# A change to a kernel

A Trainium2 kernel in raw Bass. Each change is traced through the code before it is run; then its result is given, and at the end why.

## The inputs

From the reference program:

~~~python
kernel_name = 'mk_metaformer_d2_conv_nhwc128_3f5a04'
~~~

The reference program's inputs, by name, type and shape:

~~~text
x: float32 [32, 56, 56, 128]
L0_conv_rpb_table: float32 [169, 4]
L0_conv_w_qkv: float32 [384, 128]
L0_conv_w_proj: float32 [128, 128]
L0_conv_b_proj: float32 [128]
L0_ffn_router_w: float32 [128, 8]
L0_ffn_router_b: float32 [8]
L0_ffn_expert_w: float32 [8, 128, 128]
L0_ffn_expert_b: float32 [8, 128]
L1_conv_Wf: float32 [128, 260]
L1_conv_bf: float32 [260]
L1_conv_k0: float32 [3, 3, 1, 128]
L1_conv_k1: float32 [5, 5, 1, 128]
L1_conv_k2: float32 [7, 7, 1, 128]
L1_conv_Wh: float32 [128, 128]
L1_conv_bh: float32 [128]
L1_conv_gamma: float32 [128]
L1_conv_beta: float32 [128]
L1_conv_Wp: float32 [128, 128]
L1_conv_bp: float32 [128]
L1_ffn_W: float32 [128, 128]
L1_ffn_V: float32 [128, 128]
L1_ffn_gamma: float32 [128]
L1_ffn_beta: float32 [128]
~~~

## The kernel

This version passes the check below. Parts that the changes do not touch are left out, as marked.

~~~python
from contextlib import ExitStack
import concourse.bass as bass
from concourse import mybir
F32 = mybir.dt.float32
ALU = mybir.AluOpType
ACT = mybir.ActivationFunctionType
AX = mybir.AxisListType
P = 128
C = 128
IMG = 56
PIX = IMG * IMG
WS = 7
SHIFT = 3
WTOK = WS * WS
HEADS = 4
HD = C // HEADS
EXPERTS = 8
TAPS = (3, 5, 7)
BANK = 512
MANY = 1 << 20
class Step:
# ... lines 22 to 28 left out
    def val(self, scale=1, plus=0):
        return self.loop * (self.unroll * scale) + (self.off * scale + plus)
    def slot(self, n):
        assert self.unroll % n == 0
        return self.off % n
    def turn(self, n, scale=1, plus=0):
        return self.loop * (self.unroll // n * scale) + (self.off // n * scale + plus)
def run_steps(eng, count, unroll, step, ahead=3):
    rounds = (count - 1 - ahead) // unroll
    if rounds < 3:
        for n in range(count):
            step(Step(0, unroll, n), n, n - count)
        return
    for n in range(unroll):
        step(Step(0, unroll, n), n, n - count)
    with eng.Fori(1, rounds) as it:
        for u in range(unroll):
            step(Step(it, unroll, u), MANY, -MANY)
    for n in range(rounds * unroll, count):
        step(Step(0, unroll, n), n, n - count)
def hold(eng, sem, value, ticks):
    eng.wait_ge(sem, value)
    eng.sem_inc(ticks, 1)
class Stage:
    def __init__(self, nc, name):
        self.nc, self.name, self.ctx, self.used = nc, name, ExitStack(), []
    def sb(self, name, shape):
        return self.ctx.enter_context(self.nc.sbuf_tensor(f"{self.name}_{name}", shape, F32))
    def ps(self, name, shape):
        return self.ctx.enter_context(self.nc.psum_tensor(f"{self.name}_{name}", shape, F32))
    def sem(self, name):
        self.used.append(self.ctx.enter_context(self.nc.semaphore(f"{self.name}_{name}")))
        return self.used[-1]
    def sems(self, name, n):
        return [self.sem(f"{name}{i}") for i in range(n)]
# ... lines 64 to 72 left out
def dram(ap, offset, dims):
    return bass.AP(ap.tensor, offset, [list(d) for d in dims])
def row_to_all(ap, n, offset=0):
    return dram(ap, offset, [(0, P), (1, n)])
def attention_stage(nc, B, x_win, w_qkv_t, w_proj_t, b_proj, rpb_rev, shift_mask, ident, x1):
    N = B * 8
    PAIRS, W = 4, 8
    SCALE = float(HD) ** -0.5
    EPS = 1e-6
    U = 8
    S = Stage(nc, "att")
    with S.ctx:
        idn = S.sb("idn", [P, P])
# ... lines 86 to 92 left out
        xin = S.sb("xin", [P, 8, PAIRS, C])
        stat = S.sb("stat", [P, 4, PAIRS, 6])
        mv = S.sb("mv", [P, 4, PAIRS, 2])
        rstd = S.sb("rstd", [P, 4, PAIRS])
        xn = S.sb("xn", [P, 4, PAIRS, C])
# ... lines 98 to 102 left out
        pr = S.sb("pr", [P, PAIRS * HEADS, 64])
# ... lines 104 to 113 left out
        const_in = S.sem("const_in")
        ticks = S.sem("ticks")
# ... lines 116 to 120 left out
        x_in = S.sems("x_in", 8)
# ... lines 122 to 125 left out
        centred = S.sem("centred")
# ... lines 127 to 129 left out
        xT_out, q_out, k_out, v_out = (S.sem(f"{n}_out") for n in ("xT", "q", "k", "v"))
# ... lines 131 to 147 left out
        def _(sp):
# ... lines 149 to 162 left out
            def load(n):
                s = n.slot(8)
                for odd in range(2):
                    src = dram(x_win, n.val(W * WTOK * C, odd * WTOK * C),
                               [(C, WTOK), (2 * WTOK * C, PAIRS), (1, C)])
                    sp.dma_start(xin[odd * 64:odd * 64 + WTOK, s, :, :], src).then_inc(x_in[s], 16)
            def step(n, first, last):
                if first == 0:
                    for k in range(6):
                        load(n + k)
                if last < -6:
                    if first >= 2:
                        hold(sp, x1_ready, n.val(1, -1), ticks)
                    load(n + 6)
                hold(sp, x1_ready, n.val(1, 1), ticks)
                for pair in range(PAIRS):
                    for odd in range(2):
                        off = n.val(WS * IMG * C, (2 * pair + odd) * WS * C)
                        sp.dma_start(dram(x1, off, [(IMG * C, WS), (C, WS), (1, C)]),
                                     x1s[odd * 64:odd * 64 + WTOK, n.slot(2), pair, :]).then_inc(x1_out[n.slot(2)], 16)
# ... lines 183 to 210 left out
            def step(n, first, last):
                if first == 0:
                    norm(n)
                    norm(n + 1)
                if last < -2:
                    if first >= 2:
                        pool.wait_ge(xT_out, n.val(1, -1))
                        pool.sem_inc(ticks, 1)
                    norm(n + 2)
# ... lines 220 to 268 left out
        def _(dve):
# ... lines 270 to 273 left out
            dve.wait_ge(const_in, 80)
            dve.wait_ge(rel_in, 32)
            for kind in range(2):
                for h in range(HEADS):
                    dve.tensor_tensor(bias[:, kind, h, :].rearrange("p (q j) -> p q j", j=WTOK),
                                      mask[:, kind, :].rearrange("p (q j) -> p q j", j=WTOK),
                                      relb[:, h, :].unsqueeze(1).to_broadcast([P, PAIRS, WTOK]),
                                      ALU.add).then_inc(bias_built, 1)
            def layer_stats(n):
                a, s = n.slot(4), n.slot(8)
                dve.wait_ge(x_in[s], n.turn(8, 32, 32))
                for t in range(PAIRS):
                    dve.bn_stats(stat[:, a, t, :], xin[:, s, t, :]).then_inc(stats_part, 1)
# ... lines 287 to 290 left out
            def softmax_front(n, kind):
                dve.wait_ge(scored, n.val(1, 1))
                dve.tensor_tensor(sc[:].rearrange("p (q h) j -> p h q j", h=HEADS)[:, :, :, 0:WTOK],
                                  psc[:, :, 0:PAIRS * WTOK].rearrange("p h (q j) -> p h q j", j=WTOK),
                                  bias[:, kind, :, :].rearrange("p h (q j) -> p h q j", j=WTOK), ALU.add).then_inc(biased, 1)
                dve.wait_ge(biased, n.val(1, 1))
                dve.tensor_reduce(mx[:], sc[:, :, 0:WTOK], AX.X, ALU.max).then_inc(maxed, 1)
                dve.wait_ge(maxed, n.val(1, 1))
                dve.tensor_tensor(sc[:, :, 0:WTOK], sc[:, :, 0:WTOK],
                                  mx[:].unsqueeze(2).to_broadcast([P, HEADS * PAIRS, WTOK]),
                                  ALU.subtract).then_inc(shifted, 1)
            def softmax_back(n):
                dve.wait_ge(exped, n.val(1, 1))
                dve.tensor_reduce(sm[:], pr[:, :, 0:WTOK], AX.X, ALU.add).then_inc(summed, 1)
                dve.wait_ge(summed, n.val(1, 1))
                dve.reciprocal(rs[:], sm[:]).then_inc(inverted, 1)
                dve.wait_ge(inverted, n.val(1, 1))
                dve.tensor_tensor(pr[:, :, 0:WTOK], pr[:, :, 0:WTOK],
                                  rs[:].unsqueeze(2).to_broadcast([P, HEADS * PAIRS, WTOK]),
                                  ALU.mult).then_inc(probs, 1)
            def residual(n, first):
                dve.wait_ge(projected, n.val(1, 1))
                dve.wait_ge(bproj_added, n.val(1, 1))
                if first >= 2:
                    dve.wait_ge(x1_out[n.slot(2)], n.turn(2, 16 * W))
                dve.tensor_tensor(x1s[:, n.slot(2), :, :].rearrange("p q c -> p (q c)"), pb[:, 1, :],
                                  xin[:, n.slot(8), :, :].rearrange("p q c -> p (q c)"), ALU.add).then_inc(x1_ready, 1)
            dve.wait_ge(bias_built, 2 * HEADS)
            def step(n, first, last):
                kind = n.slot(8) == 7
                if first == 0:
                    for k in range(3):
                        layer_stats(n + k)
                softmax_front(n, int(kind))
                if last < -3:
                    if first >= 1:
                        dve.wait_ge(normed, n.val())
                        dve.sem_inc(ticks, 1)
                    layer_stats(n + 3)
                softmax_back(n)
                if first >= 1:
                    residual(n - 1, first - 1)
                if last == -1:
                    residual(n, first)
            run_steps(dve, N, U, step)
        @block.tensor
        def _(pe):
            pe.wait_ge(const_in, 80)
            pe.wait_ge(zeroed_v, 2)
            pe.wait_ge(zeroed_p, 11)
            def turn(n, first):
                pe.wait_ge(normed, n.val(1, 1))
                if first >= 1:
                    pe.wait_ge(k_out, n.val())
                for t in range(PAIRS):
                    ins = pe.transpose(pf[:, 0, t * P:(t + 1) * P], xn[:, n.slot(4), t, :], idn[:])
                ins.then_inc(f0_full, 1)
            def qk(n, first):
                pe.wait_ge(xT_out, n.val(1, 1))
# ... lines 350 to 373 left out
            def turn_probs(n, first):
# ... lines 375 to 377 left out
                for half in range(2):
                    if half == 1 and first >= 1:
                        hold(pe, x1_ready, n.val(), ticks)
                    for pair in range(PAIRS):
                        at = pair * HEADS + 2 * half
# ... lines 383 to 404 left out
            def step(n, first, last):
                if first == 0:
                    turn(n, 0)
                    qk(n, 0)
                    values(n)
                if last < -1:
                    turn(n + 1, 1)
# ... lines 412 to 424 left out
                    attend(n)
                    project(n)
            run_steps(pe, N, U, step)
def expert_stage(nc, B, x1, router_w, router_b, expert_w, expert_b, erank, ident, x2):
    T = 7
    GROUP = T * P
    N = B * PIX // GROUP
# ... lines 432 to 458 stand in the diff
        one = S.sb("one", [P, 2, T, E])
# ... lines 460 to 471 stand in the diff
        paired = S.sb("paired", [P, 2, 2, C])
        others = S.sb("others", [P, 2, C])
        px = S.ps("px", [P, 2, BANK])
        pr = S.ps("pr", [P, BANK])
        pe_out = S.ps("pe_out", [P, 2, 2, BANK])
# ... lines 477 to 525 stand in the diff
                    hold(pool, normed_act, n.val(1, -1), ticks)
                hold(pool, stats, n.val(1, 1), ticks)
                pool.tensor_scalar(rstd[:, a, :], mv[:, a, :, 1], EPS, None, ALU.add).then_inc(eps_added, 1)
                pool.wait_ge(eps_added, n.val(1, 1))
                pool.tensor_tensor(rstd[:, a, :], rstd[:, a, :], halfneg[:], ALU.pow).then_inc(rstd_done, 1)
            def norm(n, t):
# ... lines 532 to 538 stand in the diff
                hold(pool, scaled_ready, n.val(T, t + 1), ticks)
                pool.tensor_tensor(paired[:, b, :, :], scaled[:, b, 0:2, :], scaled[:, b, 2:4, :], ALU.add)\
                    .then_inc(paired_ready, 1)
            def join(n, t, first):
                b = (n.off * T + t) % 2
                if first >= 1 or t >= 2:
                    hold(pool, mixed, n.val(T, t - 1), ticks)
                pool.wait_ge(paired_ready, n.val(T, t + 1))
                pool.tensor_tensor(others[:, b, :], paired[:, b, 0, :], paired[:, b, 1, :], ALU.add)\
                    .then_inc(others_ready, 1)
            def step(n, first, last):
                if first == 0:
                    for k in range(2):
                        scale(n + k, k)
                        for t in range(TP):
                            norm(n + k, t)
                for t in range(T):
                    pair(n, t, first)
                    if 1 <= t <= TP and last < -2:
                        norm(n + 2, t - 1)
                    join(n, t, first)
                    if t == 0 and last < -2:
                        scale(n + 2, first + 2)
                        hold(pool, turned[1], n.val(1, 1), ticks)
            run_steps(pool, N, U, step, 4)
        @block.scalar
# ... lines 565 to 571 stand in the diff
            def norm(n):
# ... lines 573 to 588 stand in the diff
                    act.wait_ge(paired_ready, n.val(T, t - 1))
                    act.sem_inc(ticks, 1)
                act.wait_ge(expert_done, n.val(T, t + 1))
                for e in range(4):
                    g = gate[:, n.slot(2), t, 4 + e:5 + e]
                    ins = act.activation(scaled[:, b, e, :], pe_out[:, b, 1, e * C:(e + 1) * C], ACT.Identity, scale=g)
# ... lines 595 to 624 stand in the diff
                a = n.slot(2)
                hold(dve, rstd_done, n.val(1, 1), ticks)
                dve.scalar_tensor_tensor(out=nmean[:, a, TP:T], in0=mv[:, a, TP:T, 0], scalar=-1.0, in1=rstd[:, a, TP:T],
                                         op0=ALU.mult, op1=ALU.mult).then_inc(nmean_done, 1)
            def layer_stats_end(n):
                a = n.slot(2)
                hold(dve, stats_part, n.val(T, T), ticks)
                for t in range(T):
                    ins = dve.bn_aggr(mv[:, a, t, :], stat[:, a, t, :])
                ins.then_inc(stats, 1)
            ranks = rank[:].unsqueeze(1).to_broadcast([P, T, E])
            def wide(x):
                return x.unsqueeze(2).to_broadcast([P, T, E])
# ... lines 638 to 675 stand in the diff
            def route_between(n, t, place, more):
# ... lines 677 to 698 stand in the diff
                if first >= 1 or t >= 2:
                    hold(dve, joined, n.val(T, t - 1), ticks)
# ... lines 701 to 709 stand in the diff
                route_between(n, t, 2, more)
                hold(dve, mixing, n.val(T * MIX, MIX * t + 1), ticks)
                gated(n, t, 3, odd[:, b, :])
                route_between(n, t, 3, more)
                if first >= 1 or t >= 1:
                    add_others(n, t - 1)
                route_between(n, t, 4, more)
                hold(dve, mixing, n.val(T * MIX, MIX * t + 2), ticks)
                gated(n, t, 2, acc[:, n.slot(3), t, :])
                route_between(n, t, 5, more)
            def tile_of(n, t):
                m, u = (n, t) if t >= 0 else (n - 1, T - 1)
                return acc[:, m.slot(3), u, :], (n.off * T + t) % 2
            def add_odd(n, t):
                a, b = tile_of(n, t)
                hold(dve, mixing, n.val(T * MIX, MIX * (t + 1)), ticks)
                dve.tensor_tensor(a, a, odd[:, b, :], ALU.add).then_inc(joined, 1)
            def add_others(n, t):
# ... lines 728 to 730 left out
                dve.tensor_tensor(a, a, others[:, b, :], ALU.add).then_inc(mixed, 1)
            def step(n, first, last):
                if first == 0:
                    for k in range(3):
                        if k >= 1:
                            negate(n + k - 1)
                        if k == 2:
                            hold(dve, normed, n.val(TP, TP), ticks)
                        layer_stats(n + k, 0, T)
# ... lines 740 to 746 stand in the diff
                    if last < -2 and t == 2:
                        negate(n + 2)
                    if last < -3 and t == 5:
                        hold(dve, normed, n.val(TP, 2 * TP), ticks)
# ... lines 751 to 759 stand in the diff
                    layer_stats_end(n + 3)
# ... lines 761 to 773 stand in the diff
            def logits(n, first):
                pe.wait_ge(xT_out[1], n.val(1, 1))
                if first >= 1:
                    pe.wait_ge(routing, n.val(ROUTE_OPS))
# ... lines 778 to 796 stand in the diff
                    hold(pe, mixing, n.val(T * 4, 4 * (t - 1)), ticks)
                    hold(pe, scaled_ready, n.val(T, t - 1), ticks)
                for half in range(2):
                    ins = pe.matmul(pe_out[:, b, half, :], xnT[:, n.slot(2), t, :],
                                    we[:, half * 4:half * 4 + 4, :].rearrange("d e c -> d (e c)"), start=True, stop=True)
                ins.then_inc(expert_done, 1)
            def step(n, first, last):
# ... lines 804 to 811 stand in the diff
                        if t == 0:
# ... lines 813 to 822 stand in the diff
GROUPS = C // QUAD
ODD = IMG // 2 + 1
EVEN = IMG // 2
BLOCKS = (2, 3, 5)
FURTHEST = (64, 128, 256)
G_LEN = tuple(P - 1 + P * b for b in BLOCKS)
G_OFF = (0, G_LEN[0], G_LEN[0] + G_LEN[1])
# ... lines 830 to 834 left out
def load_rolled(eng, dst, pitch, src, n, rows, sem):
    for half in range(2):
        for row, tile, tiles in rows[half]:
            for col, w0, ws in COLS:
                p0 = half * pitch + w0
                eng.dma_start(dst[p0:p0 + ws, tile:tile + tiles, :],
                              dram(src, n.val(PIX * C, (row * IMG + col) * C),
                                   [(C, ws), (2 * IMG * C, tiles), (1, C)])).then_inc(sem, 16)
def focal_input_stage(nc, B, x2, Wf, bf, edge_mask, ident, q, c0, gates):
    EPS = 1e-6
    OUT = 2 * C + 4
    CH = 4
    CHUNKS = [(t, min(CH, ODD - t)) for t in range(0, ODD, CH)]
    NCH = len(CHUNKS)
    assert CHUNKS[-1][1] == 1
    N = B * NCH
    U = 2 * NCH
    AHEAD = 4 + NCH
    S = Stage(nc, "foc")
    with S.ctx:
        idn = S.sb("idn", [P, P])
# ... lines 856 to 860 left out
        xin = S.sb("xin", [P, 2, ODD, C])
        stat = S.sb("stat", [P, CH, 6])
        mv = S.sb("mv", [P, 4, CH, 2])
        rstd = S.sb("rstd", [P, 4, CH])
        nmean = S.sb("nmean", [P, 4, CH])
        xn = S.sb("xn", [P, 2, 4, C])
# ... lines 867 to 870 left out
        px = S.ps("px", [P, 2, BANK])
        py = S.ps("py", [P, 2, 2, BANK])
        ticks = S.sem("ticks")
        const_in = S.sem("const_in")
        zeroed = S.sem("zeroed")
        filled = S.sem("filled")
        cbias_built = S.sem("cbias_built")
        x_in = S.sems("x_in", 2)
        stats_part, stats, eps_added, rstd_done = (S.sem(f"{k}") for k in ("stats_part", "stats", "eps_added", "rstd_done"))
        nmean_done = S.sem("nmean_done")
        normed, turned, xT_out = S.sem("normed"), S.sem("turned"), S.sem("xT_out")
        made, ctx_read, gates_read, q_read = S.sem("made"), S.sem("ctx_read"), S.sem("gates_read"), S.sem("q_read")
        q_biased = S.sem("q_biased")
        q_out, c_out, g_out = S.sems("q_out", 2), S.sems("c_out", 2), S.sems("g_out", 2)
# ... lines 885 to 887 left out
        def pairs(n):
            t0, tn = CHUNKS[n.off % NCH]
# ... lines 890 to 893 left out
        def _(sp):
            for dst, src in ((idn[:], ident), (wf[:], Wf), (bias[:], row_to_all(bf, OUT)), (edge[:], edge_mask)):
                sp.dma_start(dst, src).then_inc(const_in, 16)
# ... lines 897 to 927 left out
        def _(pool):
            for s in range(2):
                pool.memset(xin[:, s, :, :], 0.0).then_inc(zeroed, 1)
            pool.memset(halfneg[:], -0.5).then_inc(filled, 1)
            pool.wait_ge(filled, 1)
            pool.wait_ge(const_in, 64)
            def scale(n, first):
# ... lines 935 to 938 left out
                pool.tensor_scalar(rstd[:, a, 0:tn], mv[:, a, 0:tn, 1], EPS, None, ALU.add).then_inc(eps_added, 1)
                pool.wait_ge(eps_added, n.val(1, 1))
                pool.tensor_tensor(rstd[:, a, 0:tn], rstd[:, a, 0:tn], halfneg[:, 0:tn], ALU.pow).then_inc(rstd_done, 1)
            def add_bias(n):
                m, c = image(n)
                t0, tn = CHUNKS[c]
                hold(pool, q_read, n.val(2, 2), ticks)
                x = qs[:, m.slot(2), t0:t0 + tn, :]
                pool.tensor_tensor(x, x, bias[:, 0:C].unsqueeze(1).to_broadcast([P, tn, C]), ALU.add).then_inc(q_biased, 1)
            def step(n, first, last):
                if first == 0:
                    for k in range(4):
                        scale(n + k, k)
                if last < -4:
                    scale(n + 4, first + 4)
                add_bias(n)
            run_steps(pool, N, U, step, AHEAD)
        @block.scalar
        def _(act):
            act.wait_ge(const_in, 64)
            def normalise(n, first):
                m, c = image(n)
                t0, tn = CHUNKS[c]
                act.wait_ge(nmean_done, n.val(1, 1))
                if first >= 2:
                    act.sem_inc(ticks, 1)
# ... lines 965 to 969 left out
            def turned_out(n, first):
                tn = CHUNKS[n.off % NCH][1]
                act.wait_ge(turned, n.val(1, 1))
                if first >= 2:
                    act.sem_inc(ticks, 1)
                    act.wait_ge(made, n.val(2, -2))
                act.activation(xnT[:, n.slot(2), 0:tn * P], px[:, n.slot(2), 0:tn * P], ACT.Copy).then_inc(xT_out, 1)
            def step(n, first, last):
# ... lines 978 to 986 left out
                if c == 0 and first >= 2 * NCH:
                    act.wait_ge(q_out[m.slot(2)], m.turn(2, 32))
                    act.sem_inc(ticks, 1)
                for y, t, tn, up, value in pairs(n):
                    act.wait_ge(gates_read, value)
                    act.activation(qs[:, m.slot(2), t:t + tn, :], py[:, y, 0:tn, 0:C], ACT.Copy).then_inc(q_read, up)
            run_steps(act, N, U, step, AHEAD)
        @block.vector
        def _(dve):
            dve.wait_ge(const_in, 64)
            for k in range(4):
                dve.tensor_scalar(cbias[:, k, :], bias[:, C:2 * C], edge[:, k:k + 1], None, ALU.mult).then_inc(cbias_built, 1)
            dve.wait_ge(cbias_built, 4)
            def layer_stats(n):
                m, c = image(n)
                t0, tn = CHUNKS[c]
# ... lines 1003 to 1043 left out
        def _(pe):
            pe.wait_ge(const_in, 64)
            def turn(n, first):
                tn = CHUNKS[n.off % NCH][1]
                hold(pe, normed, n.val(1, 1), ticks)
                if first >= 2:
                    hold(pe, xT_out, n.val(1, -1), ticks)
                for t in range(tn):
                    ins = pe.transpose(px[:, n.slot(2), t * P:(t + 1) * P], xn[:, n.slot(2), t, :], idn[:])
                ins.then_inc(turned, 1)
            def step(n, first, last):
                if first == 0:
                    turn(n, 0)
                if last < -1:
                    turn(n + 1, first + 1)
                pe.wait_ge(xT_out, n.val(1, 1))
                t0, _ = CHUNKS[n.off % NCH]
                for y, t, tn, up, value in pairs(n):
                    if first >= 1:
                        hold(pe, gates_read, n.val(2, y - 1), ticks)
                        hold(pe, q_read, n.val(2, y - 1), ticks)
                    for j in range(tn):
                        at = (t + j - t0) * P
                        ins = pe.matmul(py[:, y, j, 0:OUT], xnT[:, n.slot(2), at:at + P], wf[:], start=True, stop=True)
                    ins.then_inc(made, up)
            run_steps(pe, N, U, step, AHEAD)
def convolution_stage(nc, B, c0, gates, kernels, gap_mask, ctx_all):
    N = C
    HALF = B // 2
    U = 8
# ... lines 1074 to 1077 left out
    S = Stage(nc, "conv")
    with S.ctx:
        gvec = S.sb("gvec", [C, G_ALL])
        ones = S.sb("ones", [P, P])
        gap = S.sb("gap", [P, 1])
        gate = S.sb("gate", [P, 4, B, EVEN])
# ... lines 1084 to 1100 left out
        ticks = S.sem("ticks")
        zeroed = S.sem("zeroed")
        taps_in, gvec_out = S.sem("taps_in"), S.sem("gvec_out")
        const_in = S.sem("const_in")
# ... lines 1105 to 1117 left out
        def _(sp):
            sp.wait_ge(zeroed, 1)
            for k, size in enumerate(TAPS):
                r = size // 2
                at = G_OFF[k] + P - 1 + FURTHEST[k] - r * ROW - r
# ... lines 1123 to 1139 left out
            def load(g):
                s = g.slot(2)
                sp.dma_start(cin[:, s, :, :, :].rearrange("p b j c -> p (b j c)"),
                             dram(c0, g.val(P * B * ODD * PER), [(B * ODD * PER, P), (1, B * ODD * PER)]))\
                  .then_inc(c0_in[s], 16)
                hold(sp, rows_made[s], g.turn(2, 48, 48), ticks)
                sp.dma_start(toep[:, s, :, :], dram(rows_dram, s * PER * P * T_ALL, [(T_ALL, P), (P * T_ALL, PER), (1, T_ALL)]))\
                  .then_inc(toep_in[s], 16)
# ... lines 1148 to 1174 left out
            def step(n, first, last):
                pool.wait_ge(activated[1], n.val(1, 1))
                if first >= 1:
                    pool.sem_inc(ticks, 1)
                    pool.wait_ge(combined, n.val())
                pool.tensor_tensor(g2[:], c2[:, n.slot(2), :, 2:2 + EVEN], gate[:, 1, :, :], ALU.mult).then_inc(gated2, 1)
            run_steps(pool, N, U, step, AHEAD)
        @block.scalar
        def _(act):
# ... lines 1184 to 1190 left out
            def gelu(k, n, first):
                dst, slots = (c1, c2, c3)[k], (4, 2, 2)[k]
# ... lines 1193 to 1269 left out
            def step(n, first, last):
                if first >= 1:
                    combine(n - 1, first - 1)
                if last < -1:
                    first_gate(n, first)
                    products(n, first)
            run_steps(dve, N + 1, U, step, AHEAD)
        @block.tensor
        def _(pe):
            pe.wait_ge(zeroed, 4)
            def convolve(k, n, first, group_first):
# ... lines 1281 to 1292 left out
                for blk in order:
# ... lines 1294 to 1297 left out
                    for half in range(2):
                        b = slice(half * HALF, (half + 1) * HALF)
                        if k == 0:
                            src = cch[:, n.slot(4), b, below:below + EVEN]
                        else:
                            src = (c1, c2)[k - 1][:, n.slot((4, 2)[k - 1]), b, below + i0:below + i1]
                        ins = pe.matmul(pc[k][:, half, 0:HALF * EVEN].rearrange("p (b i) -> p b i", i=EVEN)[:, :, i0:i1],
                                        w, src, start=(blk == order[0]), stop=(blk == order[-1]), skip_group_check=True)
# ... lines 1306 to 1312 left out
            def step(n, first, last):
                if first == 0:
                    convolve(0, n, 0, 0)
                    convolve(0, n + 1, 1, 0)
                    convolve(1, n, 0, 0)
                if last < -3:
                    convolve(0, n + 2, first + 2, 0)
                if first >= 1:
                    average(n - 1, first - 1)
                if last < -2:
                    convolve(1, n + 1, first + 1, 0)
                if last < -1:
                    convolve(2, n, first, 0)
            run_steps(pe, N + 1, U, step, AHEAD)
def focal_output_stage(nc, B, ctx_all, q, x2, Wh, bh, gamma, beta, Wp, bp, ident, x3, gram):
    TOK = 2 * IMG
    CH = 4
    NCH = EVEN // CH
    EPS, EPS_T = 1e-3, 1e-5
    N = B * NCH
    U = 2 * NCH
    AHEAD = 3 + NCH
    S = Stage(nc, "mod")
    with S.ctx:
        idn = S.sb("idn", [P, P])
# ... lines 1338 to 1349 left out
        xin = S.sb("xin", [TOK, 2, EVEN, C])
# ... lines 1351 to 1356 left out
        mv = S.sb("mv", [TOK, 2, 2, CH, 2])
# ... lines 1358 to 1365 left out
        ticks = S.sem("ticks")
        const_in, filled = S.sem("const_in"), S.sem("filled")
        scaled, beta_wide, bias_made, bias_built = (S.sem(k) for k in ("scaled", "beta_wide", "bias_made", "bias_built"))
        c_in, q_in, x_in = S.sems("c_in", 2), S.sems("q_in", 2), S.sems("x_in", 2)
        x_biased = S.sem("x_biased")
        turned, cT_out, modulated = S.sem("turned"), S.sem("cT_out"), S.sem("modulated")
        biased, gated = S.sem("biased"), S.sem("gated")
# ... lines 1373 to 1378 left out
        CONSTS = 16 * 7
# ... lines 1380 to 1444 left out
            def step(n, first, last):
                if first == 0:
                    for k in range(3):
                        rsqrt(n + k, 0, EPS, k)
                    add_bias(n)
                    rsqrt(n, 1, EPS_T, 0)
                    add_bias(n + 1)
                if last < -3:
                    rsqrt(n + 3, 0, EPS, first + 3)
                if last < -1:
                    rsqrt(n + 1, 1, EPS_T, first + 1)
                if last < -2:
                    add_bias(n + 2)
# ... lines 1458 to 1657 left out
def recurrent_stage(nc, B, x3, gram, W, w_t, v_t, gamma, beta, ident, out):
    TC = 16
    N = PIX // TC
    COLS_ = TC * B
    SUB = 4
    TT = TC // SUB
    ROWS = TT * B
    EPS, EPS_T = 1e-5, 1e-5
    COUNT = float(B * PIX)
    U = 4
    S = Stage(nc, "rec")
    with S.ctx:
        idn = S.sb("idn", [P, P])
# ... lines 1671 to 1684 left out
        xin = S.sb("xin", [ROWS, 4, SUB, C])
        stat = S.sb("stat", [ROWS, SUB, 6])
        mv = S.sb("mv", [ROWS, 2, SUB, 2])
        rstd = S.sb("rstd", [ROWS, 2, SUB])
        xn = S.sb("xn", [ROWS, 2, SUB, C])
# ... lines 1690 to 1697 left out
        ticks = S.sem("ticks")
        const_in, filled, setup = S.sem("const_in"), S.sem("filled"), S.sem("setup")
        setup_pe, setup_pool = S.sem("setup_pe"), S.sem("setup_pool")
        x_in = S.sems("x_in", 4)
        stats_part, stats, eps_added, rstd_done, normed = (S.sem(k) for k in ("stats_part", "stats", "eps_added", "rstd_done", "normed"))
        turned, xT_out = S.sem("turned"), S.sem("xT_out")
# ... lines 1704 to 1708 left out
        CONSTS = 16 * 7
# ... lines 1710 to 1717 left out
            def load(n):
                for sub in range(SUB):
                    move(x3, n, xin[:, n.slot(4), sub, :], sub, x_in[n.slot(4)])
            def step(n, first, last):
                if first == 0:
                    for k in range(3):
                        load(n + k)
                if last < -3:
                    if first >= 1:
                        hold(sp, res_made, n.val(), ticks)
                    load(n + 3)
                hold(sp, res_made, n.val(1, 1), ticks)
                for sub in range(SUB):
                    move(out, n, res[:, n.slot(2), sub, :], sub, stored[n.slot(2)])
# ... lines 1732 to 1755 left out
            def step(n, first, last):
                if first == 0:
                    norm(n)
                    norm(n + 1)
                if last < -2:
                    pool.wait_ge(turned, n.val(1, 1))
                    norm(n + 2)
# ... lines 1763 to 1765 left out
            def step(n, first, last):
                a = n.slot(2)
                for t in range(TC):
                    cs = slice(t * B, (t + 1) * B)
                    if t == 0 and first >= 2:
                        act.wait_ge(y_turned, n.val(1, -1))
                        act.sem_inc(ticks, 1)
                    act.wait_ge(added, n.val(TC, t + 1))
                    act.activation(yT[:, a, cs], ph[:, a, cs], ACT.Sigmoid).then_inc(moved, 1)
# ... lines 1775 to 1907 left out
    x1 = scratch("x1", B * PIX, C)
# ... lines 1909 to 1912 left out
    gates = scratch("gates", P, 4, B, EVEN)
# ... lines 1914 to 1941 left out
        "erank": np.tile(np.arange(EXPERTS, 0, -1).astype(np.float32), (P, 1)),
# ... lines 1943 to 1986 left out
~~~

## The check

Each version is built for the chip and then run in the instruction-level simulator with its race detector on. The run must end, and the outputs must be finite and agree with the reference within bounds. A version can fail by a data race, a semaphore race, a deadlock, NaN or inf, wrong values, a read of memory that it has not written, or a refusal by the build. The simulator fills memory that was never written with NaN and refuses most reads of bytes that still belong to an earlier tile.

## Change 1, to the kernel above

~~~diff
--- before.py
+++ after.py
@@ -432,27 +432,26 @@
     EPS = 1e-5
     E = EXPERTS
     NOT_CHOSEN = -1e38
-    ROUTE_OPS = 19
-    GAP_READY = 13
+    ROUTE_OPS = 15
+    GAP_READY = 8
     TP = 5
     U = 6
     S = Stage(nc, "moe")
     with S.ctx:
         idn = S.sb("idn", [P, P])
         wr = S.sb("wr", [C, E])
-        br = S.sb("br", [P, E])
+        wr_last = S.sb("wr_last", [C, E])
         we = S.sb("we", [C, E, C])
-        be = S.sb("be", [E, C])
+        we_last = S.sb("we_last", [C, E, C])
         rank = S.sb("rank", [P, E])
         halfneg = S.sb("halfneg", [P, T])
-        xin = S.sb("xin", [P, 3, T, C])
+        xin = S.sb("xin", [P, 6, T, C])
         stat = S.sb("stat", [P, 2, T, 6])
         mv = S.sb("mv", [P, 2, T, 2])
         rstd = S.sb("rstd", [P, 2, T])
         nmean = S.sb("nmean", [P, 2, T])
         xn = S.sb("xn", [P, 2, T, C])
         xnT = S.sb("xnT", [C, 2, T, P])
-        logit = S.sb("logit", [P, T, E])
         rest = S.sb("rest", [P, T, E])
         hit = S.sb("hit", [P, 2, T, E])
         ranked = S.sb("ranked", [P, 2, T, E])
@@ -460,12 +459,9 @@
         best = S.sb("best", [P, 2, T])
         top = S.sb("top", [P, 2, T])
         gap = S.sb("gap", [P, T])
-        second = S.sb("second", [P, T])
-        total = S.sb("total", [P, T])
         share = S.sb("share", [P, 2, T])
         part = S.sb("part", [P, 2, T, E])
         gate = S.sb("gate", [P, 2, T, E])
-        gateT = S.sb("gateT", [E, T, P])
         acc = S.sb("acc", [P, 3, T, C])
         odd = S.sb("odd", [P, 2, C])
         scaled = S.sb("scaled", [P, 2, 4, C])
@@ -477,49 +473,55 @@
         ticks = S.sem("ticks")
         const_in = S.sem("const_in")
         filled = S.sem("filled")
-        x_in = S.sems("x_in", 3)
+        centred = S.sem("centred")
+        x_in = S.sems("x_in", 6)
         stats_part, stats = S.sem("stats_part"), S.sem("stats")
         eps_added, rstd_done, normed = S.sem("eps_added"), S.sem("rstd_done"), S.sem("normed")
         nmean_done, normed_act = S.sem("nmean_done"), S.sem("normed_act")
         turned, xT_out = S.sems("turned", 2), S.sems("xT_out", 2)
         logits_made = S.sem("logits_made")
         routing = S.sem("routing")
-        second_ready = S.sem("second_ready")
-        gates_turned, gT_out = S.sems("gates_turned", 2), S.sems("gT_out", 2)
-        bias_made, acc_begun = S.sems("bias_made", 2), S.sems("acc_begun", 2)
+        shares_ready = S.sem("shares_ready")
         expert_done = S.sem("expert_done")
         mixing, joined, mixed = S.sem("mixing"), S.sem("joined"), S.sem("mixed")
         scaled_ready, paired_ready, others_ready = S.sem("scaled_ready"), S.sem("paired_ready"), S.sem("others_ready")
         x2_out = S.sems("x2_out", 3)
         block = S.block()
         HALVES = ((0, 4), (4, T))
+        MIX = 4
         CONSTS = 16 * 6
+        BIASES = 16 * 2
         @block.sync
         def _(sp):
-            for dst, src in ((idn[:], ident), (wr[:], router_w), (br[:], row_to_all(router_b, E)),
+            for dst, src in ((idn[:], ident), (wr[:], router_w), (wr_last[:], row_to_all(router_w, E, (C - 1) * E)),
                              (we[:], dram(expert_w, 0, [(C, C), (C * C, E), (1, C)])),
-                             (be[:], expert_b), (rank[:], erank)):
+                             (we_last[:], dram(expert_w, (C - 1) * C, [(0, C), (C * C, E), (1, C)])), (rank[:], erank)):
                 sp.dma_start(dst, src).then_inc(const_in, 16)
+            sp.wait_ge(centred, 2)
+            sp.dma_start(wr[C - 1:C, :], dram(router_b, 0, [(E, 1), (1, E)])).then_inc(const_in, 16)
+            sp.dma_start(we[C - 1:C, :, :], dram(expert_b, 0, [(E * C, 1), (C, E), (1, C)])).then_inc(const_in, 16)
             def load(n):
-                sp.dma_start(xin[:, n.slot(3), :, :], dram(x1, n.val(GROUP * C), [(T * C, P), (1, T * C)]))\
-                  .then_inc(x_in[n.slot(3)], 16)
-            def step(n, first, last):
-                if first == 0:
-                    for k in range(min(3, N)):
+                sp.dma_start(xin[:, n.slot(6), :, :], dram(x1, n.val(GROUP * C), [(T * C, P), (1, T * C)]))\
+                  .then_inc(x_in[n.slot(6)], 16)
+            def step(n, first, last):
+                if first == 0:
+                    for k in range(min(4, N)):
                         load(n + k)
-                if last < -3:
-                    hold(sp, acc_begun[1], n.val(1, 1), ticks)
-                    load(n + 3)
+                if last < -4:
+                    if first >= 2:
+                        hold(sp, mixing, n.val(T * MIX, -T * MIX), ticks)
+                    load(n + 4)
                 hold(sp, mixed, n.val(T, T), ticks)
                 sp.dma_start(dram(x2, n.val(GROUP * C), [(T * C, P), (1, T * C)]), acc[:, n.slot(3), :, :])\
                   .then_inc(x2_out[n.slot(3)], 16)
-            run_steps(sp, N, U, step, 4)
+            run_steps(sp, N, U, step, 5)
             for s in range(3):
                 sp.wait_ge(x2_out[s], 16 * ((N + 2 - s) // 3))
         @block.gpsimd
         def _(pool):
             pool.memset(halfneg[:], -0.5).then_inc(filled, 1)
-            pool.wait_ge(filled, 1)
+            pool.memset(xn[:], 1.0).then_inc(filled, 1)
+            pool.wait_ge(filled, 2)
             def scale(n, first):
                 a = n.slot(2)
                 if first >= 2:
@@ -532,7 +534,7 @@
                 a = n.slot(2)
                 if t == 0:
                     hold(pool, rstd_done, n.val(1, 1), ticks)
-                pool.tensor_scalar(xn[:, a, t, :], xin[:, n.slot(3), t, :], mv[:, a, t, 0:1],
+                pool.tensor_scalar(xn[:, a, t, 0:C - 1], xin[:, n.slot(6), t, 0:C - 1], mv[:, a, t, 0:1],
                                    rstd[:, a, t:t + 1], ALU.subtract, ALU.mult).then_inc(normed, 1)
             def pair(n, t, first):
                 b = (n.off * T + t) % 2
@@ -565,7 +567,8 @@
         def _(act):
             def front(n, first):
                 if first >= 1:
-                    act.wait_ge(mixed, n.val(T, -T))
+                    act.wait_ge(expert_done, n.val(T, -T))
+                    act.sem_inc(ticks, 1)
                 for b, (t0, t1) in enumerate(HALVES):
                     act.wait_ge(turned[b], n.val(1, 1))
                     act.activation(xnT[:, n.slot(2), t0:t1, :], px[:, b, 0:(t1 - t0) * P], ACT.Copy).then_inc(xT_out[b], 1)
@@ -573,16 +576,13 @@
                 a = n.slot(2)
                 hold(act, nmean_done, n.val(1, 1), ticks)
                 for t in range(TP, T):
-                    ins = act.activation(xn[:, a, t, :], xin[:, n.slot(3), t, :], ACT.Identity,
+                    ins = act.activation(xn[:, a, t, 0:C - 1], xin[:, n.slot(6), t, 0:C - 1], ACT.Identity,
                                          bias=nmean[:, a, t:t + 1], scale=rstd[:, a, t:t + 1])
                 ins.then_inc(normed_act, 1)
-            def second_weight(n):
+            def shares(n):
                 act.wait_ge(routing, n.val(ROUTE_OPS, GAP_READY))
-                act.activation(second[:], gap[:], ACT.Exp).then_inc(second_ready, 1)
-            def gates(n):
-                for b, (t0, t1) in enumerate(HALVES):
-                    act.wait_ge(gates_turned[b], n.val(1, 1))
-                    act.activation(gateT[:, t0:t1, :], px[0:E, b, 0:(t1 - t0) * P], ACT.Copy).then_inc(gT_out[b], 1)
+                act.activation(share[:, 0, :], gap[:], ACT.Sigmoid, scale=-1.0)
+                act.activation(share[:, 1, :], gap[:], ACT.Sigmoid).then_inc(shares_ready, 1)
             def pick(n, t, first):
                 b = (n.off * T + t) % 2
                 if first >= 1 or t >= 2:
@@ -595,30 +595,30 @@
                 ins.then_inc(scaled_ready, 1)
             def step(n, first, last):
                 if first == 0:
+                    act.wait_ge(filled, 2)
                     norm(n)
                     norm(n + 1)
                     front(n, 0)
-                    second_weight(n)
-                    gates(n)
+                    shares(n)
                 for t in range(T):
                     pick(n, t, first)
                     if last < -1:
                         if t == 0:
                             front(n + 1, first)
-                        if t == 3:
-                            second_weight(n + 1)
-                        if t == 5:
-                            gates(n + 1)
+                        if t == 2:
+                            shares(n + 1)
                     if t == 4 and last < -2:
                         norm(n + 2)
             run_steps(act, N, U, step, 4)
         @block.vector
         def _(dve):
             dve.wait_ge(const_in, CONSTS)
+            dve.tensor_tensor(wr[:], wr[:], wr_last[:], ALU.subtract).then_inc(centred, 1)
+            dve.tensor_tensor(we[:], we[:], we_last[:], ALU.subtract).then_inc(centred, 1)
             def layer_stats(n, t0, t1):
-                a, s = n.slot(2), n.slot(3)
+                a, s = n.slot(2), n.slot(6)
                 if t0 == 0:
-                    hold(dve, x_in[s], n.turn(3, 16, 16), ticks)
+                    hold(dve, x_in[s], n.turn(6, 16, 16), ticks)
                 for t in range(t0, t1):
                     dve.bn_stats(stat[:, a, t, :], xin[:, s, t, :]).then_inc(stats_part, 1)
             def negate(n):
@@ -638,38 +638,30 @@
             def route(n, k):
                 if k == 0:
                     dve.wait_ge(logits_made, n.val(1, 1))
-                    ins = dve.tensor_tensor(logit[:], pr[:, 0:T * E].rearrange("p (t e) -> p t e", e=E),
-                                            br[:].unsqueeze(1).to_broadcast([P, T, E]), ALU.add)
-                    ins.then_inc(routing, 1)
-                    return
-                if k == 13:
-                    hold(dve, second_ready, n.val(1, 1), ticks)
-                dve.wait_ge(routing, n.val(ROUTE_OPS, k))
-                i = 0 if k <= 6 else 1
-                x, at = (logit, rest)[i], (1, 7)[i]
-                if k == at:
-                    ins = dve.tensor_reduce(best[:, i, :], x[:], AX.X, ALU.max)
-                elif k == at + 1:
-                    ins = dve.tensor_tensor(hit[:, i, :, :], x[:], wide(best[:, i, :]), ALU.is_equal)
-                elif k == at + 2:
+                else:
+                    dve.wait_ge(routing, n.val(ROUTE_OPS, k))
+                if k == 12:
+                    hold(dve, shares_ready, n.val(1, 1), ticks)
+                logit = pr[:, 0:T * E].rearrange("p (t e) -> p t e", e=E)
+                i = 0 if k <= 5 else 1
+                x = (logit, rest[:])[i]
+                if k in (0, 6):
+                    ins = dve.tensor_reduce(best[:, i, :], x, AX.X, ALU.max)
+                elif k in (1, 8):
+                    ins = dve.tensor_tensor(hit[:, i, :, :], x, wide(best[:, i, :]), ALU.is_equal)
+                elif k in (2, 9):
                     ins = dve.tensor_tensor(ranked[:, i, :, :], hit[:, i, :, :], ranks, ALU.mult)
-                elif k == at + 3:
+                elif k in (3, 10):
                     ins = dve.tensor_reduce(top[:, i, :], ranked[:, i, :, :], AX.X, ALU.max)
-                elif k == at + 4:
+                elif k in (4, 11):
                     ins = dve.tensor_tensor(one[:, i, :, :], ranked[:, i, :, :], wide(top[:, i, :]), ALU.is_equal)
-                elif k == 6:
+                elif k == 5:
                     ins = dve.scalar_tensor_tensor(out=rest[:], in0=one[:, 0, :, :], scalar=NOT_CHOSEN,
-                                                   in1=logit[:], op0=ALU.mult, op1=ALU.add)
-                elif k == 12:
+                                                   in1=logit, op0=ALU.mult, op1=ALU.add)
+                elif k == 7:
                     ins = dve.tensor_tensor(gap[:], best[:, 1, :], best[:, 0, :], ALU.subtract)
-                elif k == 13:
-                    ins = dve.tensor_scalar(total[:], second[:], 1.0, None, ALU.add)
-                elif k == 14:
-                    ins = dve.reciprocal(share[:, 0, :], total[:])
-                elif k == 15:
-                    ins = dve.tensor_tensor(share[:, 1, :], share[:, 0, :], second[:], ALU.mult)
-                elif k in (16, 17):
-                    ins = dve.tensor_tensor(part[:, k - 16, :, :], one[:, k - 16, :, :], wide(share[:, k - 16, :]), ALU.mult)
+                elif k in (12, 13):
+                    ins = dve.tensor_tensor(part[:, k - 12, :, :], one[:, k - 12, :, :], wide(share[:, k - 12, :]), ALU.mult)
                 else:
                     ins = dve.tensor_tensor(gate[:, n.slot(2), :, :], part[:, 0, :, :], part[:, 1, :, :], ALU.add)
                 ins.then_inc(routing, 1)
@@ -677,22 +669,13 @@
                 k = 6 * (t - 1) + place - 4
                 if more and 0 <= k < ROUTE_OPS:
                     route(n + 1, k)
-            def begin(n, first):
-                if first >= 2:
-                    dve.wait_ge(x2_out[n.slot(3)], n.turn(3, 16))
-                for b, (t0, t1) in enumerate(HALVES):
-                    dve.wait_ge(bias_made[b], n.val(1, 1))
-                    dve.tensor_tensor(acc[:, n.slot(3), t0:t1, :],
-                                      px[:, b, 0:(t1 - t0) * C].rearrange("p (t c) -> p t c", c=C),
-                                      xin[:, n.slot(3), t0:t1, :], ALU.add).then_inc(acc_begun[b], 1)
-            MIX = 4
-            def gated(n, t, e, into, start=False):
+            def gated(n, t, e, into, start=False, onto=None):
                 g = gate[:, n.slot(2), t, e:e + 1]
                 src = pe_out[:, (n.off * T + t) % 2, 0, e * C:(e + 1) * C]
                 if start:
                     dve.tensor_scalar(into, src, g, None, ALU.mult).then_inc(mixing, 1)
                 else:
-                    dve.scalar_tensor_tensor(out=into, in0=src, scalar=g, in1=into, op0=ALU.mult, op1=ALU.add)\
+                    dve.scalar_tensor_tensor(out=into, in0=src, scalar=g, in1=into if onto is None else onto, op0=ALU.mult, op1=ALU.add)\
                        .then_inc(mixing, 1)
             def mix(n, t, first, more):
                 b = (n.off * T + t) % 2
@@ -701,9 +684,9 @@
                 dve.wait_ge(expert_done, n.val(T, t + 1))
                 gated(n, t, 1, odd[:, b, :], start=True)
                 route_between(n, t, 0, more)
-                if t == 0:
-                    hold(dve, acc_begun[1], n.val(1, 1), ticks)
-                gated(n, t, 0, acc[:, n.slot(3), t, :])
+                if t == 0 and first >= 3:
+                    hold(dve, x2_out[n.slot(3)], n.turn(3, 16), ticks)
+                gated(n, t, 0, acc[:, n.slot(3), t, :], onto=xin[:, n.slot(6), t, :])
                 route_between(n, t, 1, more)
                 if first >= 1 or t >= 1:
                     add_odd(n, t - 1)
@@ -740,7 +723,6 @@
                         layer_stats_end(n + k)
                     for k in range(ROUTE_OPS):
                         route(n, k)
-                    begin(n, 0)
                 more = last < -1
                 for t in range(T):
                     mix(n, t, first, more)
@@ -751,9 +733,7 @@
                         layer_stats(n + 3, 0, 4)
                     if last < -3 and t == 6:
                         layer_stats(n + 3, 4, T)
-                if more:
-                    begin(n + 1, first + 1)
-                else:
+                if not more:
                     add_odd(n, T - 1)
                     add_others(n, T - 1)
                 if last < -3:
@@ -761,13 +741,13 @@
             run_steps(dve, N, U, step, 4)
         @block.tensor
         def _(pe):
-            pe.wait_ge(const_in, CONSTS)
+            pe.wait_ge(const_in, CONSTS + BIASES)
             def turn(n, first):
                 hold(pe, normed_act, n.val(1, 1), ticks)
                 pe.wait_ge(normed, n.val(TP, TP))
                 for b, (t0, t1) in enumerate(HALVES):
                     if first >= 1:
-                        pe.wait_ge(acc_begun[b], n.val())
+                        pe.wait_ge(xT_out[b], n.val())
                     for t in range(t0, t1):
                         ins = pe.transpose(px[:, b, (t - t0) * P:(t - t0 + 1) * P], xn[:, n.slot(2), t, :], idn[:])
                     ins.then_inc(turned[b], 1)
@@ -778,19 +758,6 @@
                 for t in range(T):
                     ins = pe.matmul(pr[:, t * E:(t + 1) * E], xnT[:, n.slot(2), t, :], wr[:], start=True, stop=True)
                 ins.then_inc(logits_made, 1)
-            def turn_gates(n):
-                pe.wait_ge(routing, n.val(ROUTE_OPS, ROUTE_OPS))
-                for b, (t0, t1) in enumerate(HALVES):
-                    for t in range(t0, t1):
-                        ins = pe.transpose(px[0:E, b, (t - t0) * P:(t - t0 + 1) * P], gate[:, n.slot(2), t, :], idn[:])
-                    ins.then_inc(gates_turned[b], 1)
-            def gated_bias(n):
-                for b, (t0, t1) in enumerate(HALVES):
-                    pe.wait_ge(gT_out[b], n.val(1, 1))
-                    for t in range(t0, t1):
-                        ins = pe.matmul(px[:, b, (t - t0) * C:(t - t0 + 1) * C], gateT[:, t, :], be[:],
-                                        start=True, stop=True)
-                    ins.then_inc(bias_made[b], 1)
             def experts(n, t, first):
                 b = (n.off * T + t) % 2
                 if first >= 1 or t >= 2:
@@ -804,8 +771,6 @@
                 if first == 0:
                     turn(n, 0)
                     logits(n, 0)
-                    turn_gates(n)
-                    gated_bias(n)
                 for t in range(T):
                     experts(n, t, first)
                     if last < -1:
@@ -813,10 +778,6 @@
                             turn(n + 1, 1)
                         if t == 1:
                             logits(n + 1, 1)
-                        if t == 5:
-                            turn_gates(n + 1)
-                        if t == 6:
-                            gated_bias(n + 1)
             run_steps(pe, N, U, step, 4)
 ROW = 64
 QUAD = 4
~~~

### Trace

1. The hunks in order:
- Constants: `ROUTE_OPS` 19 to 15, `GAP_READY` 13 to 8.
- SBUF: `wr_last` and `we_last` are new; `br`, `be`, `logit`, `second`, `total` and `gateT` go; `xin` has 6 slots.
- Semaphores: `centred`, `shares_ready` and six `x_in` come; the gate, bias and `acc_begun` ones go.
- sync: biases are loaded over row 127 of `wr` and `we`; loads run 4 ahead behind `mixing`.
- gpsimd: `xn` is set to 1.0; `norm` writes columns 0:127.
- scalar: `front` waits on `expert_done`; `shares` replaces `second_weight` and `gates`.
- vector: weights are centred; routing reads `pr` in PSUM; `begin` goes; `gated` gets `onto`.
- tensor: waits for 128 on `const_in`; `turn` waits on `xT_out`; `turn_gates` and `gated_bias` go.

2. Space. `xin` gains 3*7*128*4 = 10752 bytes per partition and `we_last` 4096; `gateT` gives back 3584 and `be` 512. The stage's large buffers (`xin` 21504, `acc` 10752, `xn` and `xnT` 7168 each, `we` and `we_last` 4096 each) stay far below the roughly 208 KiB. PSUM is unchanged at 2+1+4 = 7 banks.

3. Does the algebra hold? Normalised `xn` sums to zero over channels, so xn[127] = -sum(xn[0:127]). Then sum xn[d]*w[d] equals the sum over d<127 of xn[d]*(w[d]-w[127]). `wr_last` takes offset (C-1)*E on every partition; `we_last` takes (C-1)*C with strides (0, C*C, 1), which is w[e,127,c]. Row 127 becomes the bias and meets the constant 1.0. The expert bias is multiplied by the gate along with the expert output, as `gate @ be` did. Only rounding differs.

4. Can the setup mix up `const_in`? Six DMAs bring it to 96. The vector engine waits for 96, subtracts twice and raises `centred` to 2. Only then does sync issue the two bias DMAs, so none of their increments can fill the 96. The tensor engine waits for 96+32 = 128, the full sum, which covers both subtractions through sync. The shapes [1,8] and [1,8,128] match. Sync's early wait needs only `centred` from the vector engine, which in turn needs only `const_in`, so no cycle.

5. Who writes `xn` column 127? `pool.memset(xn[:], 1.0)`, followed by `pool.wait_ge(filled, 2)`; scalar also waits for 2 before its first `norm`. Later writes stop at column 126, so the 1.0 stays in both slots. PE sees it through `normed`.

6. `xin` reuse. Loads 0..3 go first, then step 0 loads 4 and step 1 loads 5, both fresh. Step 2 loads 6 into slot 0 after `mixing` >= 56-28 = 28, all of group 0. Step 10 loads 14 into slot 2 after 252, the end of group 8, the prior tenant. Do scalar and gpsimd still read it? `mixing` follows `expert_done`, which follows `xT_out`, `turned`, `normed` and `normed_act`, so their norms have ended. `turn(6,16,16)` gives 16 for groups 0..5 and 32 for group 6, and U=6 divides. With ahead 5, the last looped step has last <= -7, so `last < -4` holds there.

7. Routing order: 0 best0, 1 hit0, 2 ranked0, 3 top0, 4 one0, 5 rest, 6 best1, 7 gap, 8 to 11 second choice, 12 and 13 part, 14 gate. That is 15 operations, and gap is the eighth, so `GAP_READY` is 8. `i` is 0 through k=5. `Sigmoid(-gap)` is 1/(1+exp(gap)), the old `share[0]`; `Sigmoid(gap)` is the old product. Each operation has one PSUM input at most: k=1 takes `logit` and `best`, k=5 takes `one` and `logit`. The Trainium skill's PSUM page allows VectorE one PSUM tensor input.

8. `pr` lives longer now, until k=5. `logits(n+1)` waits for `routing` >= 15(n+1), the whole of group n, so PE cannot write the bank under those reads. k=0 has no routing wait, but `logits_made` carries that same wait, so `best[:, 0]` is safe too.

9. Could `shares` deadlock? In step n scalar asks for k=7 of n+1 after `pick(n,2)`. The formula k = 6(t-1)+place-4 puts k=7 at t=2, place 5, and k=12 at t=3, place 4. To reach t=2 place 5 the vector engine needs expert tile 2 and `others_ready` for tile 1, which need picks 0 and 1 only. Before k=12 it needs tile 2's pick, already made. No cycle. In the first trip scalar does `front(0)`, `shares(0)` after `routing` 8, and the vector engine resumes at k=12. `share` is rewritten only once `routing` passes 15(n+1)+8, beyond the parts of group n; `gap` is protected by `shares_ready`.

10. `gate` is now written at t=4, place 0. Has scalar finished with slot (n-1)%2? `expert_done` for (n,4) follows `scaled_ready` >= 7n+3, which exceeds the 7n picks of groups through n-1. Closed.

11. Waits that left with `begin` and the gate blocks. `px` is now read only by `front`, and `turn(n+1)` waits for `xT_out[b]` >= n+1 per bank. `xnT`: `front(2)` waits for `expert_done` >= 7, all experts of group 0, after `logits(0)` on PE. PE matmuls complete in program order by the tensor engine page. `front(1)` enters a fresh slot.

12. `acc`: the first write of group n is `gated(n,0,0)`, behind `x2_out[n%3]` >= 16*(n//3): at n=3 that is 16, store 0; at n=7 it is 32, stores 1 and 4. The write is out-of-place onto `xin`, which `layer_stats(n)` awaited long before. `gated(2)` waits for 4t+2, so it reads the finished sum; `gated(3)` waits for 4t+1, the start of `odd`. MIX stays 4.

13. Load pace. `layer_stats(n+3)` in vector step n needs load n+3, issued in sync step n-1. That step starts after `mixed` 7(n-1), met in vector step n-1 at t=0 by `add_others` of the last tile of n-2. Its own `mixing` 28(n-2) is already met, so the load precedes the need. The tail drops `begin` and keeps the last two adds.

14. No fault was found. The riskiest accesses are the reload of `xin` four groups ahead, closed by `n.val(T * MIX, -T * MIX)`, and the longer `pr` reads, closed by `routing` in `logits`. Residual risk lies in rounding near routing ties and in the unprinted lines. The forecast is a pass.

Verdict before the run: it passes the check (chance of passing: 88 in 100).

### Result

The version failed with a data race.

~~~text
RaceCondition: Single-core race (core 0)
READ(moe_gate) without proper synchronization with prior op WRITE(moe_gate) which is DVE instruction #3912, but this READ is only synchronized with DVE instructions through #3911.
Prior Instruction I-8608 : DVE TensorTensor wait:S[moe_routing]>=14 out=[dt.float32@moe_gate_set:[[112, 128], [1, 56]]] in=[dt.float32@moe_part_set:[[112, 128], [1, 56]], dt.float32@moe_part_set+56:[[112, 128], [1, 56]]] op=AluOpType.add  update:S[moe_routing]++1
Current Instruction I-8610 : DVE TensorScalarPtr wait:S[moe_expert_done]>=1 out=[dt.float32@moe_odd_set:[[256, 128], [1, 128]]] in=[dt.float32@moe_pe_out_set+128:[[2048, 128], [1, 128]], dt.float32@moe_gate_set+1:[[112, 128], [1, 1]]] op0=AluOpType.mult reverse0=False op1=AluOpType.bypass reverse1=False apply_transpose=False is_tensor_scalar_addr=False is_scalar_tensor_tensor=False is_tensor_tensor_scan=False negate_second_output=False  update:S[moe_mixing]++1
~~~

## Trying a fix

The message concerns `gate` in the first group. Prior instruction I-8608, DVE #3912, is route k=14: it waits for `routing` >= 14, writes `gate` and raises `routing` to 15. I-8610, the first `gated` (e=1), reads `gate` after waiting only for `expert_done` >= 1; it is synchronized through #3911. PE raises `expert_done` without needing count 15, and DVE queue order does not complete the write. Previously `turn_gates` waited for all routing and `begin` waited for the resulting bias; deleting them removed that path. `pick` has the same slip: `shares` sees only count 8, then ACT reads gate columns 4 to 7. The repair here gives both readers count 15(n+1) before tile 0. Waiting in both readers leaves `experts` free of routing.

~~~diff
--- before.py
+++ after.py
@@ -589,4 +589,6 @@
                     act.wait_ge(paired_ready, n.val(T, t - 1))
                     act.sem_inc(ticks, 1)
+                if t == 0:
+                    hold(act, routing, n.val(ROUTE_OPS, ROUTE_OPS), ticks)
                 act.wait_ge(expert_done, n.val(T, t + 1))
                 for e in range(4):
@@ -682,4 +684,6 @@
                 if first >= 1 or t >= 2:
                     hold(dve, joined, n.val(T, t - 1), ticks)
+                if t == 0:
+                    hold(dve, routing, n.val(ROUTE_OPS, ROUTE_OPS), ticks)
                 dve.wait_ge(expert_done, n.val(T, t + 1))
                 gated(n, t, 1, odd[:, b, :], start=True)
~~~

Both readers of `gate` now follow k=14. No cycle arises: k=14 for the next group stands at t=4, place 0, before either engine reaches that group's tile 0, and the first group's routing needs only `shares`, issued before the first pick. The next `routing` increment follows `logits`, which waits for the same 15(n+1). No buffer is added. A further fault hidden behind this early race, especially in reuse of slots, is the main risk. Chance of passing: 84 in 100.

The patched version passed the check.

The pass confirms that the two `hold` lines together close the race; neither was tested alone, and the patched version was not run on a chip. The message names only the vector reader; that `pick` raced too is read from the code. They cure the fault and take back no line of the change. In the forecast, "needs only `shares`" is too narrow: `route` at k=0 also waits for `logits_made`, which PE raises before its first `experts`, so the absence of a cycle stands.

## Why change 1 failed

Queue order on the vector engine does not count as completion: a reader needs a wait, or on that engine an explicit drain, that covers the last write. The Trainium skill's VectorE page supports this with a `[P,1]` statistic measured stale as the next operation's scalar when no semaphore stood between them, so a chip is at risk too. Before the change, `turn_gates` waited for all 19 routing operations; vector inherited that through `bias_made`, and scalar through `gates_turned`.

The trace in hindsight. Step 14 was wrong: it forecast a pass and put the residual risk in rounding and in unprinted lines, while the gap stands in printed code. Steps 10 and 11 left that gap open; what step 10 says of the overwrite holds. Step 10 asked only whether `gate` could be overwritten too early ("Has scalar finished with slot (n-1)%2?") and never whether the new value had landed before its readers. Step 11 set out to list the waits that left with `begin` and the gate blocks, yet did not follow the removed `pe.wait_ge(routing, n.val(ROUTE_OPS, ROUTE_OPS))` and `dve.wait_ge(bias_made[b], n.val(1, 1))` to the readers of `gate`.

The printed startup shows the gap: `for k in range(ROUTE_OPS): route(n, k)` with `begin(n, 0)` deleted, then `mix(n, 0, ...)`.

Later groups have a longer path. Their `gate` is written at t=4, and `experts(n, 0)` waits for `mixing` >= 28n-4, which later vector instructions raise. Tracing a steady trip alone can therefore hide the fault; the first trip exposes it. The patched version waits in every group, so it does not rest on that path.

To carry over. When a change deletes a block that consumed a result, list every other reader of that result, on the producer's own engine too, and find for every trip, the first included, a wait, direct or inherited through another engine, or on the producer's own engine an explicit drain, that covers the last write and not just the one before it.
